# A change to a kernel

A Trainium2 kernel in Tile for eight cores. Each change is traced through the code before it is run; then its result is given, and at the end why.

## The inputs

From the reference program:

~~~python
kernel_name = 'mk_xattn_ffn_d1_seqx_r8_c86f24'
~~~

The reference program's inputs, by name, type and shape, before any split over the cores:

~~~text
x: bfloat16 [16, 128, 256]
ctx_1024: bfloat16 [16, 128, 128]
fside_BxSx2_0: bfloat16 [16, 128, 2]
L0_xattn_Wq: bfloat16 [256, 256]
L0_xattn_Wkv: bfloat16 [128, 512]
L0_xattn_Wout: bfloat16 [256, 256]
L0_xattn_bout: bfloat16 [256]
L0_ffn_gate_w: bfloat16 [256, 8]
L0_ffn_gate_b: bfloat16 [8]
L0_ffn_w1: bfloat16 [8, 256, 1024]
L0_ffn_b1: bfloat16 [8, 1024]
L0_ffn_w2: bfloat16 [8, 1024, 256]
L0_ffn_b2: bfloat16 [8, 256]
~~~

## The kernel

This version passes the check below.

~~~python
import numpy as np
import ml_dtypes
import concourse.bass as bass
import concourse.tile as tile
from concourse import mybir
BF = mybir.dt.bfloat16
F32 = mybir.dt.float32
I32 = mybir.dt.int32
I16 = mybir.dt.int16
U32 = mybir.dt.uint32
ACTF = mybir.ActivationFunctionType
ALU = mybir.AluOpType
ENG = mybir.EngineType
ALL = ("core_a", "core_b", "hbm")
T = 256
OFF = 256
BOUT = 8
def input_shard_spec():
    return {
        "x": (ALL, None, None),
        "ctx_1024": (ALL, None, None),
        "fside_BxSx2_0": (ALL, None, None),
    }
def _constants():
    p = np.arange(128)
    ident = np.eye(128)
    before = (p[:, None] < p[None, :]).astype(np.float64) - OFF * ident
    hsel = (p[:, None] // 8 == np.arange(16)[None, :]).astype(np.float64)
    headmask = ((p[:, None] % 32) // 8 == np.arange(4)[None, :]).astype(np.float64)
    cb = np.concatenate([ident, before, hsel, headmask], axis=1).astype(ml_dtypes.bfloat16)
    expand = np.zeros((16, 2, 2, 128))
    for c in range(2):
        for b in range(2):
            for d in range(128):
                pf = (d % 8) // 2
                sign = 1.0 if c == 0 or d % 2 == 1 else -1.0
                expand[c * 8 + b * 4 + pf, c, b, d] = sign
    expand = expand.reshape(16, 512).astype(ml_dtypes.bfloat16)
    turn = np.zeros((2, 2, 4, 2))
    turn[0, :, :, 0] = 1.0 / (2 * np.pi)
    turn[0, :, :, 1] = 0.01 / (2 * np.pi)
    turn[1, 0] = 0.25
    cf = np.concatenate([turn.reshape(-1), np.arange(8), [-0.5, -0.5]])
    cf = np.broadcast_to(cf, (128, cf.size)).astype(np.float32)
    cf = np.ascontiguousarray(cf).view(ml_dtypes.bfloat16)
    return np.ascontiguousarray(np.concatenate([cf, cb], axis=1)), expand
def kernel(tc, ins, outs):
    nc = tc.nc
    out = outs[0]
    cb_np, ex_np = _constants()
    cb_d = nc.inline_tensor(cb_np, name="const_bf")
    ex_d = nc.inline_tensor(ex_np, name="const_ex")
    mm = nc.tensor.matmul
    V, S, P, G = nc.vector, nc.scalar, nc.tensor, nc.gpsimd
    with (
        tc.sbuf_pool(name="sb", bufs=1) as sb,
        tc.sbuf_pool(name="wk", bufs=2) as wk,
        tc.psum_pool(name="pb", bufs=2) as pbig,
        tc.psum_pool(name="pq", bufs=2) as pq,
        tc.psum_pool(name="pm0", bufs=1) as pm0,
        tc.psum_pool(name="pm1", bufs=1) as pm1,
        tc.manual_schedule(engines={ENG.PE, ENG.Activation, ENG.DVE, ENG.Pool, ENG.SP}),
    ):
        def m0(shape, name, dtype=F32):
            return pm0.tile(shape, dtype, name=name, tag="m0")
        def big(shape, name, dtype=F32):
            return pbig.tile(shape, dtype, name=name, tag="big")
        def m1(shape, name, dtype=F32):
            return pm1.tile(shape, dtype, name=name, tag="m1")
        warm_t = sb.tile([128, 512], BF, name="warm_t")
        V.memset(warm_t[:], 0.0)
        x = sb.tile([128, 2, 256], BF, name="x")
        nc.sync.dma_start(out=x[:], in_=ins["x"].rearrange("b p d -> p b d"))
        pos = sb.tile([128, 4], BF, name="pos")
        nc.sync.dma_start(out=pos[:].rearrange("p (b q) -> p b q", b=2),
                          in_=ins["fside_BxSx2_0"].rearrange("b p d -> p b d"))
        cb = sb.tile([128, 84 + 276], BF, name="cb")
        nc.sync.dma_start(out=cb[:], in_=cb_d[:, :])
        wq = sb.tile([128, 2, 256], BF, name="wq")
        nc.sync.dma_start(out=wq[:], in_=ins["L0_xattn_Wq"].rearrange("(c p) n -> p c n", p=128))
        wkv = sb.tile([128, 512], BF, name="wkv")
        nc.sync.dma_start(out=wkv[:], in_=ins["L0_xattn_Wkv"][:, :])
        ctx = sb.tile([128, 2, 128], BF, name="ctx")
        nc.sync.dma_start(out=ctx[:], in_=ins["ctx_1024"].rearrange("b p d -> p b d"))
        ex = sb.tile([16, 2, 2, 128], BF, name="ex")
        nc.sync.dma_start(out=ex[:].rearrange("p a b d -> p (a b d)"), in_=ex_d[:, :])
        wo = sb.tile([128, 2, 256], BF, name="wo")
        nc.sync.dma_start(out=wo[:], in_=ins["L0_xattn_Wout"].rearrange("(c p) n -> p c n", p=128))
        ones = sb.tile([128, 128], BF, name="ones")
        G.memset(ones[:], 1.0)
        b1 = sb.tile([128, 128], BF, name="b1")
        G.memset(b1[:], 0.0)
        b2 = sb.tile([128, 256], BF, name="b2")
        G.memset(b2[:], 0.0)
        vaug = sb.tile([128, 2, 32, 9], BF, name="vaug")
        V.memset(vaug[:, :, :, 8:9], 1.0)
        gw = sb.tile([128, 2, 8], BF, name="gw")
        gb = sb.tile([128, 8], BF, name="gb")
        boc = sb.tile([128, 2], BF, name="boc")
        G.dma_start(out=gw[:], in_=ins["L0_ffn_gate_w"].rearrange("(c p) n -> p c n", p=128))
        G.dma_start(out=boc[:], in_=ins["L0_xattn_bout"].rearrange("(c p) -> p c", p=128))
        G.dma_start(out=gb[:], in_=ins["L0_ffn_gate_b"][:].unsqueeze(0).to_broadcast([128, 8]))
        G.dma_start(out=b2[BOUT:BOUT + 1, :], in_=ins["L0_xattn_bout"][:].unsqueeze(0))
        nc.sync.dma_start(out=b1[0:64, :], in_=ins["L0_ffn_b1"].rearrange("e (c f) -> (e c) f", f=128))
        nc.sync.dma_start(out=b2[0:8, :], in_=ins["L0_ffn_b2"][:, :])
        w1 = sb.tile([128, 8, 2, 1024], BF, name="w1")
        w2 = sb.tile([128, 8, 8, 256], BF, name="w2")
        for e in range(8):
            nc.sync.dma_start(out=w1[:, e], in_=ins["L0_ffn_w1"][e].rearrange("(c p) f -> p c f", p=128))
            nc.sync.dma_start(out=w2[:, e], in_=ins["L0_ffn_w2"][e].rearrange("(c p) d -> p c d", p=128))
        turn_m = cb[:, 0:32].bitcast(F32)
        turn_a = cb[:, 32:64].bitcast(F32)
        iota8 = cb[:, 64:80].bitcast(F32)
        mhalf = cb[:, 80:84].bitcast(F32)
        ident = cb[:, 84:212]
        before = cb[:, 212:340]
        hsel = cb[:, 340:356]
        hmask = cb[:, 356:360]
        def warm(n, alloc):
            w_p = alloc([128, 512], "w_p")
            for _ in range(n):
                mm(w_p[:], lhsT=warm_t[:, 0:128], rhs=warm_t[:], start=True, stop=True)
        junk = sb.tile([128, 4], F32, name="junk")
        S.activation(out=junk[:, 0:1], in_=warm_t[:, 0:1], func=ACTF.Sin)
        warm(6, m0)
        st = sb.tile([128, 2, 6], F32, name="st")
        mv = sb.tile([128, 2, 2], F32, name="mv")
        rstd = sb.tile([128, 2], F32, name="rstd")
        xn = sb.tile([128, 2, 256], BF, name="xn")
        for b in range(2):
            V.bn_stats(out=st[:, b], in_=x[:, b])
        for b in range(2):
            V.bn_aggr(out=mv[:, b], in_=st[:, b])
        u = sb.tile([128, 16], F32, name="u")
        ui = sb.tile([128, 16], I32, name="ui")
        V.tensor_tensor(out=u[:].rearrange("p (c q f) -> p c q f", c=2, q=4),
                        in0=pos[:].unsqueeze(1).unsqueeze(3).to_broadcast([128, 2, 4, 2]),
                        in1=turn_m.rearrange("p (c q f) -> p c q f", c=2, q=4), op=ALU.mult)
        G.tensor_scalar(out=rstd[:], in0=mv[:, :, 1], scalar1=1e-5, scalar2=None, op0=ALU.add)
        G.tensor_tensor(out=rstd[:], in0=rstd[:], in1=mhalf, op=ALU.pow)
        V.tensor_tensor(out=u[:], in0=u[:], in1=turn_a, op=ALU.add)
        V.tensor_copy(out=ui[:], in_=u[:])
        V.tensor_tensor(out=u[:], in0=u[:], in1=ui[:], op=ALU.subtract)
        V.scalar_tensor_tensor(out=u[:], in0=u[:], scalar=0.5, in1=u[:], op0=ALU.is_gt, op1=ALU.subtract)
        wqs = sb.tile([128, 2, 128, 2], BF, name="wqs")
        wks = sb.tile([128, 128, 2], BF, name="wks")
        wqv = wq[:].rearrange("p c (n t) -> p c n t", t=2)
        wkv_ = wkv[:, 0:256].rearrange("p (n t) -> p n t", t=2)
        cs = sb.tile([128, 16], BF, name="cs")
        for t in range(2):
            S.copy(out=wqs[:, :, :, t], in_=wqv[:, :, :, 1 - t])
        xT = sb.tile([128, 2, 2, 128], BF, name="xT")
        xT_p = m1([128, 4, 128], "xT_p", BF)
        for b in range(2):
            for c in range(2):
                P.transpose(xT_p[:, 2 * b + c], x[:, b, c * 128:(c + 1) * 128], ident)
        S.activation(out=cs[:], in_=u[:], func=ACTF.Sin, scale=-6.283184)
        gmid_p = m0([128, 8], "gmid_p")
        for c in range(2):
            mm(gmid_p[:], lhsT=ones[:], rhs=gw[:, c], start=c == 0, stop=c == 1)
        cm = sb.tile([128, 8], F32, name="cm")
        V.tensor_scalar(out=cm[:], in0=gmid_p[:], scalar1=1.0 / 256, scalar2=None, op0=ALU.mult)
        for t in range(2):
            G.tensor_copy(out=wks[:, :, t], in_=wkv_[:, :, 1 - t])
        hm4 = sb.tile([128, 4, 128], BF, name="hm4")
        G.tensor_copy(out=hm4[:], in_=hmask.unsqueeze(2).to_broadcast([128, 4, 128]))
        bor = sb.tile([128, 2, 128], BF, name="bor")
        G.tensor_copy(out=bor[:], in_=boc[:].unsqueeze(2).to_broadcast([128, 2, 128]))
        brow = sb.tile([128, 128], BF, name="brow")
        G.tensor_copy(out=brow[:], in_=ident[:, BOUT:BOUT + 1].to_broadcast([128, 128]))
        iota = sb.tile([128, 2 * T], I16, name="iota")
        G.iota(iota[:], pattern=[[1, 2 * T]], base=-OFF, channel_multiplier=0)
        slots = sb.tile([128, T], BF, name="slots")
        G.tensor_copy(out=slots[:], in_=iota[:, 0:T])
        wqsf = wqs[:].rearrange("p c n t -> p c (n t)")
        wksf = wks[:].rearrange("p n t -> p (n t)")
        for b in range(2):
            V.tensor_scalar(out=xn[:, b], in0=x[:, b], scalar1=mv[:, b, 0:1], scalar2=rstd[:, b:b + 1],
                            op0=ALU.subtract, op1=ALU.mult)
        gwf = sb.tile([128, 2, 8], F32, name="gwf")
        gwp = sb.tile([128, 2, 2, 8], BF, name="gwp")
        warm(2, big)
        csT_p = m0([16, 128], "csT_p", BF)
        P.transpose(csT_p[:], cs[:], ident)
        csT = sb.tile([16, 128], BF, name="csT")
        S.copy(out=csT[:], in_=csT_p[:])
        xnT = sb.tile([128, 2, 2, 128], BF, name="xnT")
        xnT_p = [pbig.tile([128, 2, 128], BF, name=f"xnT_p{b}", tag="big") for b in range(2)]
        ctxT = sb.tile([128, 2, 128], BF, name="ctxT")
        tab = sb.tile([128, 2, 2, 128], BF, name="tab")
        for c in range(2):
            P.transpose(xnT_p[0][:, c], xn[:, 0, c * 128:(c + 1) * 128], ident)
        V.tensor_copy(out=xnT[:, 0], in_=xnT_p[0][:])
        V.tensor_copy(out=xT[:].rearrange("p b c t -> p (b c t)"), in_=xT_p[:].rearrange("p a t -> p (a t)"))
        ctxT_p = m0([128, 2, 128], "ctxT_p", BF)
        for b in range(2):
            P.transpose(ctxT_p[:, b], ctx[:, b], ident)
        S.copy(out=ctxT[:], in_=ctxT_p[:])
        tab_t = pbig.tile([128, 2, 512], F32, name="tab_p", tag="big")
        tab_p = [tab_t[:, b, 0:256].rearrange("p (c t) -> p c t", c=2) for b in range(2)]
        for c in range(2):
            mm(tab_p[0][:, c], lhsT=ex[:, c, 0], rhs=csT[:], start=True, stop=True)
        S.copy(out=tab[:, :, 0], in_=tab_p[0])
        for c in range(2):
            P.transpose(xnT_p[1][:, c], xn[:, 1, c * 128:(c + 1) * 128], ident)
        V.tensor_copy(out=xnT[:, 1], in_=xnT_p[1][:])
        warm(1, m0)
        for c in range(2):
            mm(tab_p[1][:, c], lhsT=ex[:, c, 1], rhs=csT[:], start=True, stop=True)
        S.copy(out=tab[:, :, 1], in_=tab_p[1])
        S.activation(out=junk[:, 1:2], in_=warm_t[:, 0:1], func=ACTF.Exp)
        rot = [[sb.tile([128, 2, 128], BF, name=f"rot{b}{c}") for c in range(2)] for b in range(2)]
        bd = [[sb.tile([128, 4, 128], BF, name=f"bd{b}{c}") for c in range(2)] for b in range(2)]
        pt = [[sb.tile([128, 16, 128], BF, name=f"pt{b}{c}") for c in range(2)] for b in range(2)]
        sq = [[sb.tile([128, 2, 128], BF, name=f"sq{b}{c}") for c in range(2)] for b in range(2)]
        qkp = {}
        def project(b, c):
            qk_p = qkp[b, c] = pq.tile([128, 2, 2, 128], F32, name="qk_p", tag="qk")
            for s, wq_ in enumerate((wq[:], wqsf)):
                for kc in range(2):
                    mm(qk_p[:, s, 0], lhsT=wq_[:, kc, c * 128:(c + 1) * 128], rhs=xnT[:, b, kc],
                       start=kc == 0, stop=kc == 1)
            for s, wk_ in enumerate((wkv[:, 0:256], wksf)):
                mm(qk_p[:, s, 1], lhsT=wk_[:, c * 128:(c + 1) * 128], rhs=ctxT[:, b], start=True, stop=True)
        rt = {}
        def rope_mult(b, c):
            t1 = rt[b, c] = wk.tile([128, 2, 2, 128], BF, name="t1")
            V.tensor_tensor(out=t1[:], in0=qkp[b, c][:],
                            in1=tab[:, :, b].unsqueeze(2).to_broadcast([128, 2, 2, 128]), op=ALU.mult)
        def rope_add(b, c):
            t1 = rt[b, c]
            V.tensor_tensor(out=rot[b][c][:], in0=t1[:, 0], in1=t1[:, 1], op=ALU.add)
        def rope_spread(b, c):
            V.tensor_tensor(out=bd[b][c][:], in0=rot[b][c][:, 0].unsqueeze(1).to_broadcast([128, 4, 128]),
                            in1=hm4[:], op=ALU.mult)
            G.tensor_tensor(out=sq[b][c][:], in0=rot[b][c][:], in1=rot[b][c][:], op=ALU.mult)
        def scores(i):
            b, c, g2 = i // 4, i // 2 % 2, i % 2
            s_p = pbig.tile([128, 2, 512], F32, name="s_p", tag="big")
            for gg in range(2):
                g = 2 * g2 + gg
                mm(s_p[:, gg], lhsT=rot[b][c][32 * g:32 * g + 32, 1],
                   rhs=bd[b][c][32 * g:32 * g + 32].rearrange("p j t -> p (j t)"), start=True, stop=True)
            S.activation(out=pt[b][c][:, 8 * g2:8 * g2 + 8].rearrange("p h t -> p (h t)"),
                         in_=s_p[:].rearrange("p a n -> p (a n)"), func=ACTF.Exp, scale=float(1.0 / np.sqrt(8.0)))
        def value_projection(b):
            v_p = m1([128, 256], "v_p")
            mm(v_p[:], lhsT=ctxT[:, b], rhs=wkv[:, 256:512], start=True, stop=True)
            return v_p
        def value_copy(b, v_p):
            V.tensor_copy(out=vaug[:, b, :, 0:8], in_=v_p[:].rearrange("p (h d) -> p h d", d=8))
        project(0, 0)
        rope_mult(0, 0)
        rope_add(0, 0)
        project(0, 1)
        woT_p = m1([128, 2, 2, 128], "woT_p", BF)
        for c in range(2):
            for i in range(2):
                P.transpose(woT_p[:, c, i], wo[:, i, c * 128:(c + 1) * 128], ident)
        warm(5, m0)
        woT = sb.tile([128, 2, 256], BF, name="woT")
        S.copy(out=woT[:].rearrange("p c n -> p (c n)"), in_=woT_p[:].rearrange("p c i n -> p (c i n)"))
        V.tensor_tensor(out=gwf[:], in0=gw[:], in1=cm[:].unsqueeze(1).to_broadcast([128, 2, 8]), op=ALU.subtract)
        rope_spread(0, 0)
        V.tensor_copy(out=gwp[:, 0], in_=gwf[:])
        scores(0)
        rope_mult(0, 1)
        V.tensor_tensor(out=gwp[:, 1], in0=gwf[:], in1=gwp[:, 0], op=ALU.subtract)
        rope_add(0, 1)
        rope_spread(0, 1)
        scores(1)
        project(1, 0)
        v_p = value_projection(0)
        warm(1, m0)
        scores(2)
        scores(3)
        project(1, 1)
        rope_mult(1, 0)
        value_copy(0, v_p)
        rope_add(1, 0)
        rope_spread(1, 0)
        wgp = sb.tile([128, 2, 2, 8], BF, name="wgp")
        wg_p = m1([128, 2, 8], "wg_p")
        for i in range(2):
            k = 0
            for hl in range(2):
                for c in range(2):
                    mm(wg_p[:, i], lhsT=woT[:, c, i * 128:(i + 1) * 128], rhs=gwp[:, hl, c], start=k == 0, stop=k == 3)
                    k += 1
        V.tensor_copy(out=wgp[:, 0], in_=wg_p[:])
        V.tensor_tensor(out=wgp[:, 1], in0=wg_p[:], in1=wgp[:, 0], op=ALU.subtract)
        scores(4)
        rope_mult(1, 1)
        v_p = value_projection(1)
        scores(5)
        rope_add(1, 1)
        x2, ap, att, aT = [], {}, {}, {}
        xn2 = [sb.tile([128, 256], BF, name=f"xn2_{b}") for b in range(2)]
        eg = [sb.tile([128, 2, 16], BF, name=f"eg{b}") for b in range(2)]
        wt = [sb.tile([128, 2], F32, name=f"wt{b}") for b in range(2)]
        lgs = {}
        x2s = sb.tile([128, 2, 256], F32, name="x2s")
        def values(b, c, alloc=m0):
            a_p = ap[b, c] = alloc([128, 16, 9], "a_p")
            for h in range(16):
                mm(a_p[:, h], lhsT=pt[b][c][:, h], rhs=vaug[:, b, 16 * c + h], start=True, stop=True)
        def weigh_values(b, c):
            a_p = ap[b, c]
            rec = wk.tile([128, 16], F32, name="rec")
            V.reciprocal(out=rec[:], in_=a_p[:, :, 8])
            att[b, c] = wk.tile([128, 16, 8], BF, name="att")
            V.tensor_tensor(out=att[b, c][:], in0=a_p[:, :, 0:8], in1=rec[:].unsqueeze(2).to_broadcast([128, 16, 8]),
                            op=ALU.mult)
        def turned(b, c):
            aT_p = m1([128, 128], "aT_p", BF)
            P.transpose(aT_p[:], att[b, c][:].rearrange("p h d -> p (h d)"), ident)
            aT[b, c] = wk.tile([128, 128], BF, name="aT")
            V.tensor_copy(out=aT[b, c][:], in_=aT_p[:])
        def base(b):
            x2t = pq.tile([128, 264], F32, name=f"x2_{b}", tag="qk")
            x2.append(x2t[:, 0:256])
            lgs[b] = x2t[:, 256:264]
            mm(x2[b], lhsT=ident, rhs=x[:, b], start=True, stop=False, skip_group_check=True)
            mm(x2[b], lhsT=brow[:], rhs=b2[:], start=False, stop=False, skip_group_check=True)
        def gate_base(b):
            for hl in range(2):
                for c in range(2):
                    for l in (xT[:, b, c], bor[:, c]):
                        mm(lgs[b], lhsT=l, rhs=gwp[:, hl, c], start=False, stop=False, skip_group_check=True)
        def project_out(b, c):
            mm(x2[b], lhsT=aT[b, c][:], rhs=wo[:, c], start=False, stop=c == 1, skip_group_check=True)
        def gate_out(b, c):
            for hl in range(2):
                mm(lgs[b], lhsT=aT[b, c][:], rhs=wgp[:, hl, c], start=False, stop=c == 1 and hl == 1,
                   skip_group_check=True)
        tmp = {}
        def norm(b):
            st2 = wk.tile([128, 6], F32, name="st2")
            mv2 = wk.tile([128, 2], F32, name="mv2")
            rs2 = wk.tile([128, 1], F32, name="rs2")
            nm2 = wk.tile([128, 1], F32, name="nm2")
            V.bn_stats(out=st2[:], in_=x2[b])
            V.bn_aggr(out=mv2[:], in_=st2[:])
            G.tensor_scalar(out=rs2[:], in0=mv2[:, 1:2], scalar1=1e-5, scalar2=None, op0=ALU.add)
            G.tensor_tensor(out=rs2[:], in0=rs2[:], in1=mhalf[:, 0:1], op=ALU.pow)
            tmp[b] = mv2, rs2, nm2
        def gate(b):
            mv2, rs2, nm2 = tmp[b]
            lg = wk.tile([128, 8], F32, name="lg")
            V.scalar_tensor_tensor(out=lg[:], in0=lgs[b], scalar=rs2[:], in1=gb[:], op0=ALU.mult, op1=ALU.add)
            top = wk.tile([128, 8], F32, name="top")
            V.max(out=top[:], in_=lg[:])
            tix = wk.tile([128, 8], U32, name="tix")
            V.max_index(out=tix[:], in_max=top[:], in_values=lg[:])
            tmp[b] = mv2, rs2, nm2, top, tix
        def choose(b):
            tix = tmp[b][4]
            i8 = iota8.unsqueeze(1).to_broadcast([128, 2, 8])
            t2 = tix[:, 0:2].unsqueeze(2).to_broadcast([128, 2, 8])
            V.tensor_tensor(out=eg[b][:, :, 0:8], in0=i8, in1=t2, op=ALU.is_equal)
            V.tensor_tensor(out=eg[b][:, :, 8:16], in0=i8, in1=t2, op=ALU.is_gt)
        def normalise(b):
            mv2, rs2, nm2, top, _ = tmp[b]
            G.tensor_scalar(out=nm2[:], in0=mv2[:, 0:1], scalar1=-1.0, scalar2=rs2[:], op0=ALU.mult, op1=ALU.mult)
            S.activation(out=xn2[b][:], in_=x2[b], func=ACTF.Identity, scale=rs2[:], bias=nm2[:])
            S.copy(out=x2s[:, b], in_=x2[b])
        def weigh_experts(b):
            top = tmp[b][3]
            dl = wk.tile([128, 1], F32, name="dl")
            G.tensor_tensor(out=dl[:], in0=top[:, 0:1], in1=top[:, 1:2], op=ALU.subtract)
            th = wk.tile([128, 1], F32, name="th")
            S.activation(out=th[:], in_=dl[:], func=ACTF.Tanh, scale=0.5)
            G.tensor_scalar(out=wt[b][:, 0:1], in0=th[:], scalar1=0.5, scalar2=0.5, op0=ALU.mult, op1=ALU.add)
            G.tensor_scalar(out=wt[b][:, 1:2], in0=th[:], scalar1=-0.5, scalar2=0.5, op0=ALU.mult, op1=ALU.add)
        values(0, 0)
        rope_spread(1, 1)
        scores(6)
        value_copy(1, v_p)
        weigh_values(0, 0)
        base(0)
        gate_base(0)
        turned(0, 0)
        values(0, 1)
        weigh_values(0, 1)
        scores(7)
        gate_out(0, 0)
        project_out(0, 0)
        warm(1, m0)
        turned(0, 1)
        values(1, 0)
        weigh_values(1, 0)
        base(1)
        gate_base(1)
        gate_out(0, 1)
        project_out(0, 1)
        norm(0)
        S.activation(out=junk[:, 2:3], in_=warm_t[:, 0:1], func=ACTF.Gelu_apprx_tanh)
        values(1, 1, big)
        turned(1, 0)
        weigh_values(1, 1)
        gate_out(1, 0)
        project_out(1, 0)
        turned(1, 1)
        gate_out(1, 1)
        project_out(1, 1)
        gate(0)
        warm(6, big)
        norm(1)
        choose(0)
        normalise(0)
        mk0 = sb.tile([128, 16], BF, name="mk0")
        G.tensor_tensor(out=mk0[:], in0=eg[0][:, 0], in1=eg[0][:, 1], op=ALU.add)
        rk_p = m0([128, 32], "rk_p")
        mm(rk_p[:, 16:32], lhsT=ones[:], rhs=mk0[:], start=True, stop=False, skip_group_check=True)
        mm(rk_p[:, 8:16], lhsT=ones[:], rhs=mk0[:, 0:8], start=False, stop=False, skip_group_check=True)
        mm(rk_p[:, 0:8], lhsT=before, rhs=mk0[:, 0:8], start=False, stop=False, skip_group_check=True)
        gate(1)
        choose(1)
        normalise(1)
        for k in range(2):
            mm(rk_p[:, 16:32], lhsT=ones[:], rhs=eg[1][:, k], start=False, stop=False, skip_group_check=True)
            mm(rk_p[:, 8:16], lhsT=before, rhs=eg[1][:, k, 0:8], start=False, stop=k == 1, skip_group_check=True)
        for b in range(2):
            weigh_experts(b)
        warm(1, big)
        y_p = [pq.tile([128, 2, T], F32, name=f"y_p{i}", tag="qk") for i in range(2)]
        for i in range(2):
            mm(y_p[i][:].rearrange("p c t -> p (c t)"), lhsT=warm_t[:, 0:128], rhs=warm_t[:], start=True, stop=True)
        cnt = sb.tile([1, 16], I32, name="cnt")
        V.tensor_scalar(out=cnt[:], in0=rk_p[0:1, 16:32], scalar1=1.0, scalar2=None, op0=ALU.max)
        rk = sb.tile([128, 32], F32, name="rk")
        V.tensor_copy(out=rk[:], in_=rk_p[:])
        bas = sb.tile([1, 8], I32, name="bas")
        V.tensor_copy(out=bas[:], in_=rk_p[0:1, 24:32])
        n_of, b_of = {}, {}
        why = "a count of tokens lies in 1..256 and a start in 0..512 by construction"
        def load_counts(q):
            for eng, name in ((ENG.DVE, "dve"), (ENG.PE, "pe"), (ENG.Activation, "act")):
                _, vals = nc.values_load_multi_w_load_instructions(
                    cnt[0:1, 4 * q:4 * q + 4], engines=[eng], min_val=1, max_val=T,
                    skip_runtime_bounds_check_because=why)
                for i, v in enumerate(vals):
                    n_of[name, 4 * q + i] = v
            _, vals = nc.values_load_multi_w_load_instructions(
                bas[0:1, 4 * q:4 * q + 4], engines=[ENG.Activation], min_val=0, max_val=2 * T,
                skip_runtime_bounds_check_because=why)
            for i, v in enumerate(vals):
                b_of[4 * q + i] = v
        yT = [sb.tile([128, 3 * T], BF, name=f"yT{c}") for c in range(2)]
        hs, xs, sels = {}, {}, {}
        def select(e):
            n = n_of["dve", e]
            r1, r2 = V.shape_register(2 * e), V.shape_register(2 * e + 1)
            V.move_shape([r1, r2], [[(1, n)], [(1, n), (T, 2)]])
            sels[e] = wk.tile([128, 2, T], BF, name="sel", bufs=3)
            for b in range(2):
                V.tensor_scalar(out=sels[e][:, b].shape_from_register(r1), in0=slots[:].shape_from_register(r1),
                                scalar1=rk[:, 8 * b + e:8 * b + e + 1], scalar2=None, op0=ALU.is_equal)
        def gather(e):
            n = n_of["pe", e]
            r2 = V.shape_register(2 * e + 1)
            p1, p2, p3, p4 = (P.shape_register(4 * e + i) for i in range(4))
            P.move_shape([p1, p2, p3, p4], [[(1, n)], [(0, n), (1, 2)], [(1, n), (T, 2)], [(0, n)]])
            g_p = m0([128, 2, T], "g_p")
            for c in range(2):
                for b in range(2):
                    mm(g_p[:, c].shape_from_register(p1), lhsT=xn2[b][:, c * 128:(c + 1) * 128],
                       rhs=sels[e][:, b].shape_from_register(p1), start=b == 0, stop=b == 1)
            xs[e] = wk.tile([128, 2, T], BF, name="xs")
            V.tensor_copy(out=xs[e][:].shape_from_register(r2), in_=g_p[:].shape_from_register(r2))
        def first(e, half):
            p1, p2, p3, _ = (P.shape_register(4 * e + i) for i in range(4))
            a1 = S.shape_register(e)
            if half == 0:
                S.move_shape([a1], [[(1, n_of["act", e]), (T, 4)]])
                hs[e] = wk.tile([128, 8, T], BF, name="hs")
            h_p = pbig.tile([128, 4, T], F32, name="h_p", tag="big")
            for q in range(2):
                k = 8 * e + 4 * half + 2 * q
                mm(h_p[:, 2 * q:2 * q + 2].shape_from_register(p3), lhsT=b1[:],
                   rhs=ident[:, k:k + 2].unsqueeze(2).to_broadcast([128, 2, T]).shape_from_register(p2),
                   start=True, stop=False, skip_group_check=True)
            for f4 in range(4):
                fc = 4 * half + f4
                for c in range(2):
                    mm(h_p[:, f4].shape_from_register(p1), lhsT=w1[:, e, c, fc * 128:(fc + 1) * 128],
                       rhs=xs[e][:, c].shape_from_register(p1), start=False, stop=c == 1, skip_group_check=True)
            S.activation(out=hs[e][:, 4 * half:4 * half + 4].shape_from_register(a1),
                         in_=h_p[:].shape_from_register(a1), func=ACTF.Gelu_apprx_tanh)
        def second(e):
            p1, p4 = P.shape_register(4 * e), P.shape_register(4 * e + 3)
            yo = [y_p[e % 2][:, 0], y_p[e % 2][:, 1]] if e < 7 else [y_p[1][:, 0], y_p[0][:, 1]]
            for c in range(2):
                mm(yo[c].shape_from_register(p1), lhsT=b2[:, c * 128:(c + 1) * 128],
                   rhs=ident[:, e:e + 1].to_broadcast([128, T]).shape_from_register(p4),
                   start=True, stop=False, skip_group_check=True)
                for fc in range(8):
                    mm(yo[c].shape_from_register(p1), lhsT=w2[:, e, fc, c * 128:(c + 1) * 128],
                       rhs=hs[e][:, fc].shape_from_register(p1), start=False, stop=fc == 7, skip_group_check=True)
                if e == 7:
                    S.copy(out=yT[c][:, bass.ds(b_of[e], T)], in_=yo[c])
            if e < 7:
                for c in (1, 0):
                    S.copy(out=yT[c][:, bass.ds(b_of[e], T)], in_=yo[c])
        ct = sb.tile([128, 4, 2, 128], BF, name="ct")
        A = sb.tile([128, 2, 2, 2 * T], BF, name="A")
        sk = sb.tile([128, 2, 2], F32, name="sk")
        prod = sb.tile([128, 2, 2, 8], F32, name="prod")
        srk = sb.tile([128, 2, 8], F32, name="srk")
        def slot_ids():
            G.tensor_tensor(out=srk[:], in0=rk[:, 0:16].rearrange("p (b e) -> p b e", b=2),
                            in1=rk[:, 24:32].unsqueeze(1).to_broadcast([128, 2, 8]), op=ALU.add)
            for b in range(2):
                G.tensor_tensor(out=prod[:, b], in0=eg[b][:, :, 0:8],
                                in1=srk[:, b].unsqueeze(1).to_broadcast([128, 2, 8]), op=ALU.mult)
            V.reduce_sum(out=sk[:], in_=prod[:], axis=mybir.AxisListType.X)
        def weigh(b):
            for k in range(2):
                V.tensor_scalar(out=A[:, b, k], in0=iota[:], scalar1=sk[:, b, k:k + 1],
                                scalar2=wt[b][:, k:k + 1], op0=ALU.is_equal, op1=ALU.mult)
        def combine_tile(s):
            ct_p = m1([128, 2, 128], "ct_p")
            for b in range(2):
                for k in range(2):
                    mm(ct_p[:, b], lhsT=A[:, b, k, s * 128:(s + 1) * 128], rhs=ident, start=k == 0, stop=k == 1)
            V.tensor_copy(out=ct[:, s], in_=ct_p[:])
        y = [[sb.tile([128, 2, 128], BF, name=f"y{h}{c}") for c in range(2)] for h in range(2)]
        def turn_back(half, cs=(0, 1)):
            yp_t = pbig.tile([128, 2, 8, 128], BF, name="yp", tag="big")
            yp = yp_t[:, :, 0:2]
            for c in cs:
                for s in range(2):
                    P.transpose(yp[:, c, s], yT[c][:, (2 * half + s) * 128:(2 * half + s + 1) * 128], ident)
                V.tensor_copy(out=y[half][c][:], in_=yp[:, c])
        def combine(half, c):
            for b in range(2):
                for s in range(2):
                    mm(o_p[c][:, b], lhsT=ct[:, 2 * half + s, b], rhs=y[half][c][:, s],
                       start=half == 0 and b == 0 and s == 0, stop=half == 1 and s == 1, skip_group_check=True)
        load_counts(0)
        select(0)
        select(1)
        gather(0)
        for e in range(8):
            first(e, 0)
            if e == 1:
                load_counts(1)
            if e < 7:
                gather(e + 1)
            if e < 6:
                select(e + 2)
            if e == 1:
                slot_ids()
            if e in (2, 3):
                weigh(e - 2)
            if e == 6:
                combine_tile(3)
            first(e, 1)
            if e:
                second(e - 1)
            if e in (4, 5, 6):
                combine_tile(e - 4)
        second(7)
        turn_back(0)
        warm(1, m0)
        o_p = [m0([128, 2, 128], "o_p0"), m1([128, 2, 128], "o_p1")]
        o = sb.tile([128, 2, 256], BF, name="o")
        turn_back(1)
        for c in range(2):
            combine(0, c)
        for c in range(2):
            combine(1, c)
            V.tensor_tensor(out=o[:, :, c * 128:(c + 1) * 128], in0=o_p[c][:], in1=x2s[:, :, c * 128:(c + 1) * 128],
                            op=ALU.add)
        ev = [sb.tile([128, 8, 256], BF, name=f"ev{b}") for b in range(2)]
        with tc.collective(replica_groups=[list(range(8))], shared_outs=[ev[0][:], ev[1][:]], sems=2) as cc:
            for b in range(2):
                cc.remote_dma_broadcast_einops(ev[b][:], o[:, b], remote_sem=cc.sems[b], repeat="R p f -> S p R f")
            for b in range(2):
                cc.wait_inc(cc.sems[b], 16, acquire=[ev[b][:]])
        for b in range(2):
            nc.sync.dma_start(out=out.rearrange("(r b) p d -> b p r d", b=2)[b], in_=ev[b][:])
~~~

## The check

Each version is built for the chip and then run in the instruction-level simulator with its race detector on. The run must end, and the outputs must be finite and agree with the reference within bounds. A version can fail by a data race, a semaphore race, a deadlock, NaN or inf, wrong values, a read of memory that it has not written, or a refusal by the build. The simulator fills memory that was never written with NaN and refuses most reads of bytes that still belong to an earlier tile. Tile gives a tile its slot at its first write; tiles of one tag take their slots in the order in which the code first writes them, while other ready work may be reordered; a deadlock over slots is found when the kernel is built. The race detector takes semaphore waits and drains, with what follows from them, as order. Queue order serves between TensorE's matmuls and transposes, except in the row-tile case below; on another engine it does not order a compute instruction's write after an earlier compute instruction's read, whatever the distance. It also counts as data races, when nothing orders them, two engines on one PSUM bank and 32-partition quadrant, reads included; two matmuls from different row tiles of one tiling mode into one bank and quadrant; and two Pool instructions in which different Q7 cores both read or both write the same 16 partitions, the cores being counted from each operand's start partition. A wait on an engine's compute instruction covers its earlier compute instructions. Most reads of SBUF or PSUM bytes last written under another tensor's name are refused, padding included.

## Change 1, to the kernel above

~~~diff
--- before.py
+++ after.py
@@ -287,13 +287,13 @@
                 for c in range(2):
                     mm(wg_p[:, i], lhsT=woT[:, c, i * 128:(i + 1) * 128], rhs=gwp[:, hl, c], start=k == 0, stop=k == 3)
                     k += 1
-        V.tensor_copy(out=wgp[:, 0], in_=wg_p[:])
-        V.tensor_tensor(out=wgp[:, 1], in0=wg_p[:], in1=wgp[:, 0], op=ALU.subtract)
         scores(4)
         rope_mult(1, 1)
-        v_p = value_projection(1)
+        V.tensor_copy(out=wgp[:, 0], in_=wg_p[:])
         scores(5)
         rope_add(1, 1)
+        V.tensor_tensor(out=wgp[:, 1], in0=wg_p[:], in1=wgp[:, 0], op=ALU.subtract)
+        warm(1, m0)
         x2, ap, att, aT = [], {}, {}, {}
         xn2 = [sb.tile([128, 256], BF, name=f"xn2_{b}") for b in range(2)]
         eg = [sb.tile([128, 2, 16], BF, name=f"eg{b}") for b in range(2)]
@@ -374,33 +374,32 @@
             G.tensor_scalar(out=wt[b][:, 1:2], in0=th[:], scalar1=-0.5, scalar2=0.5, op0=ALU.mult, op1=ALU.add)
         values(0, 0)
         rope_spread(1, 1)
+        v_p = value_projection(1)
         scores(6)
+        weigh_values(0, 0)
+        for b in range(2):
+            base(b)
+            gate_base(b)
         value_copy(1, v_p)
-        weigh_values(0, 0)
-        base(0)
-        gate_base(0)
         turned(0, 0)
         values(0, 1)
         weigh_values(0, 1)
         scores(7)
         gate_out(0, 0)
         project_out(0, 0)
-        warm(1, m0)
         turned(0, 1)
         values(1, 0)
         weigh_values(1, 0)
-        base(1)
-        gate_base(1)
+        S.activation(out=junk[:, 2:3], in_=warm_t[:, 0:1], func=ACTF.Gelu_apprx_tanh)
+        values(1, 1, big)
         gate_out(0, 1)
         project_out(0, 1)
+        weigh_values(1, 1)
         norm(0)
-        S.activation(out=junk[:, 2:3], in_=warm_t[:, 0:1], func=ACTF.Gelu_apprx_tanh)
-        values(1, 1, big)
         turned(1, 0)
-        weigh_values(1, 1)
+        turned(1, 1)
         gate_out(1, 0)
         project_out(1, 0)
-        turned(1, 1)
         gate_out(1, 1)
         project_out(1, 1)
         gate(0)
@@ -489,7 +488,7 @@
                          in_=h_p[:].shape_from_register(a1), func=ACTF.Gelu_apprx_tanh)
         def second(e):
             p1, p4 = P.shape_register(4 * e), P.shape_register(4 * e + 3)
-            yo = [y_p[e % 2][:, 0], y_p[e % 2][:, 1]] if e < 7 else [y_p[1][:, 0], y_p[0][:, 1]]
+            yo = [y_p[e % 2][:, 0], y_p[e % 2][:, 1]] if e < 7 else [y_p[1][:, 0], m1([128, T], "y_q")[:]]
             for c in range(2):
                 mm(yo[c].shape_from_register(p1), lhsT=b2[:, c * 128:(c + 1) * 128],
                    rhs=ident[:, e:e + 1].to_broadcast([128, T]).shape_from_register(p4),
@@ -525,13 +524,11 @@
                     mm(ct_p[:, b], lhsT=A[:, b, k, s * 128:(s + 1) * 128], rhs=ident, start=k == 0, stop=k == 1)
             V.tensor_copy(out=ct[:, s], in_=ct_p[:])
         y = [[sb.tile([128, 2, 128], BF, name=f"y{h}{c}") for c in range(2)] for h in range(2)]
-        def turn_back(half, cs=(0, 1)):
-            yp_t = pbig.tile([128, 2, 8, 128], BF, name="yp", tag="big")
-            yp = yp_t[:, :, 0:2]
-            for c in cs:
-                for s in range(2):
-                    P.transpose(yp[:, c, s], yT[c][:, (2 * half + s) * 128:(2 * half + s + 1) * 128], ident)
-                V.tensor_copy(out=y[half][c][:], in_=yp[:, c])
+        def turn_back(half, c, alloc):
+            yp = alloc([128, 2, 128], f"yp{half}{c}", BF)
+            for s in range(2):
+                P.transpose(yp[:, s], yT[c][:, (2 * half + s) * 128:(2 * half + s + 1) * 128], ident)
+            V.tensor_copy(out=y[half][c][:], in_=yp[:])
         def combine(half, c):
             for b in range(2):
                 for s in range(2):
@@ -561,13 +558,14 @@
             if e in (4, 5, 6):
                 combine_tile(e - 4)
         second(7)
-        turn_back(0)
-        warm(1, m0)
-        o_p = [m0([128, 2, 128], "o_p0"), m1([128, 2, 128], "o_p1")]
+        turn_back(0, 0, big)
+        turn_back(0, 1, big)
+        turn_back(1, 0, m0)
         o = sb.tile([128, 2, 256], BF, name="o")
-        turn_back(1)
-        for c in range(2):
-            combine(0, c)
+        o_p = [big([128, 2, 128], f"o_p{c}") for c in range(2)]
+        combine(0, 0)
+        turn_back(1, 1, m1)
+        combine(0, 1)
         for c in range(2):
             combine(1, c)
             V.tensor_tensor(out=o[:, :, c * 128:(c + 1) * 128], in0=o_p[c][:], in1=x2s[:, :, c * 128:(c + 1) * 128],
~~~

### Trace

**Step 1. The hunks in order.**
- Hunk 1: the two `wgp` copies out of `wg_p` (tag m1) move between `scores(4)` and the `x2` set-up. `value_projection(1)` leaves this place and a `warm(1, m0)` is added.
- Hunk 2: `value_projection(1)` (m1) goes after `rope_spread(1, 1)`. Both `base`/`gate_base` pairs (tag qk) go after `weigh_values(0, 0)`. `value_copy(1, v_p)` follows them. The Gelu load, `values(1, 1, big)`, `weigh_values(1, 1)` and `turned(1, 1)` move earlier, and one `warm` is dropped.
- Hunk 3: for expert 7, the second half of `yo` becomes a new m1 tile `y_q` of [128, 256] F32, in place of `y_p[0][:, 1]`.
- Hunk 4: `turn_back` takes one `c` and an allocator, and its tile is [128, 2, 128] BF.
- Hunk 5: the tail uses big, big, m0 and m1 for the four transposed tiles, and big for both `o_p`.

**Step 2. Tag m1 through hunks 1 and 2.** With one slot, each tile's last read must come before the next tile's first write. In code order these are:
- `v_p`(0), read by `value_copy(0, v_p)` before the `wg_p` matmuls.
- `wg_p`, read by the copy after `rope_mult(1, 1)` and by the subtract after `rope_add(1, 1)`.
- `v_p`(1), written after `values(0, 0)` and read by `value_copy(1, v_p)`.
- `aT_p`(0,0) in `turned(0, 0)`, which follows that copy.

The four `aT_p` tiles are each copied out inside `turned`. No release lies behind the write that needs it, so no cycle arises here.

**Step 3. Tag qk.** There are two slots, and the order is project(0,0), (0,1), (1,0), (1,1), `x2_0`, `x2_1`. Are (1,0) and (1,1) free when both bases run back to back? Their only readers are `rope_mult(1, 0)` and `rope_mult(1, 1)`, both earlier in the code. Both slots are available.

On the bits: `base(b)` opens with `start=True`, which clears the whole bank. `lgs[b]`, columns 256 to 263, is first written with `start=False` onto clear bits and overwrites. The Trainium skill's PSUM page gives exactly that behaviour. `x2_1` is in another bank, so `base(1)` does not clear the bits of `x2_0`.

**Step 4. Tags m0 and big, and the `wk` tiles, in hunk 2.** `warm(1, m0)` is followed by `a_p`(0,0), read in `weigh_values(0, 0)` before `values(0, 1)`. (0,1) is read before `values(1, 0)`. `a_p`(1,1) is in big, after `scores(7)`, and `weigh_values(1, 1)` reads it before `warm(6, big)`.

`att` has two slots. (1,0) takes the slot of (0,0), already transposed. (1,1) takes the slot of (0,1), and `turned(0, 1)` comes earlier.

`aT` has two slots as well. `turned(1, 0)` and `turned(1, 1)` now both come before `gate_out(1, 0)`. The old occupants are read by `project_out(0, 0)` and `project_out(0, 1)`, both before `turned(1, 0)`. Both new tiles therefore live together in two slots, and this is enough.

**Step 5. Data readiness in hunk 2.** `values(1, 0)` reads `vaug[:, 1]`, written by `value_copy(1, v_p)` earlier. `values(1, 1)` reads `pt[1][1]`, from scores 6 and 7, both earlier. `scores(6)` needs `bd[1][1]`, and `rope_spread(1, 1)` still precedes it. `gate_out` reads `wgp`, filled in hunk 1. `norm(0)` follows `project_out(0, 1)`. The last Exp is issued before the moved Gelu activation. The reordered part holds.

**Step 6. The new `y_q`: who writes its bytes?** The line is `[y_p[1][:, 0], m1([128, T], "y_q")[:]]`. The slot was last held by `ct_p` from `combine_tile(2)`, at e = 6: [128, 2, 128] F32, that is 1024 bytes per partition. `y_q` is 256 × 4 = 1024 bytes too, so it lies on the same bytes. `ct_p` was read by `V.tensor_copy(out=ct[:, s], in_=ct_p[:])`, so the slot is released and there is no deadlock.

The writers of `y_q` at c = 1 are the bias matmul into `yo[c].shape_from_register(p1)` and eight matmuls into the same shape. `p1` is `[(1, n)]` with `n = n_of["pe", 7]`. Only columns 0 to n − 1 are written.

The reader is `S.copy(out=yT[c][:, bass.ds(b_of[e], T)], in_=yo[c])`, which carries no register shape and takes all 256 columns.

**Step 7. Does something fill columns n to 255?** For the `y_p` tiles, the line `mm(y_p[i][:].rearrange("p c t -> p (c t)"), lhsT=warm_t[:, 0:128], rhs=warm_t[:], start=True, stop=True)` writes all 512 columns with zeros under their own name. That is what makes the full-width copies of experts 0 to 6, and of `y_p[1][:, 0]` for expert 7, legal. `y_q` has no such line: it is created inside `second(7)`, and its first write is the bias matmul of width n.

How large is n? 256 tokens each choose two of eight experts, so the counts sum to 512 and the mean is 64. The copy is covered only if n = 256, which means every token choosing expert 7. With n near 64, columns 64 to 255, some 768 bytes per partition, are still `ct_p`'s.

**Step 8. Does it matter that the tail is useless?** The tail of expert 7 lands in `yT` from `b_of[7] + n` = 512 upward. `turn_back` reads only columns 0 to 511. The stale values, finite sums from `combine_tile`, would therefore never reach the output. The check, however, refuses most reads of bytes last written under another tensor's name, whatever becomes of the value. The copy at c = 1 is such a read on every schedule.

**Step 9. The tail, hunks 4 and 5.** `yp00` and `yp01` take the two big slots after the last `h_p` tiles, which the Gelu activations of `first(7, ·)` have read. `yp10` takes m0 after `g_p`(7), which `gather` copied out. `yp11` takes m1 after the `S.copy` of `y_q`. `o_p0` is first written in `combine(0, 0)`, in the slot of `yp00`, and `o_p1` in `combine(0, 1)`, in the slot of `yp01`; both were copied to `y` by VectorE before.

Each `o_p` is in its own bank, with one `start=True` at b = 0, s = 0; later columns overwrite on clear bits. The transposes write all 256 BF columns that their copy reads, and output and input are both bf16. These hunks build and hold.

**Step 10. Banks and build.** Big has 2 × 2 banks, qk has 2, m0 and m1 one each: 8 in all, and no tile grows a tag. While ScalarE copies `y_p[1][:, 0]`, TensorE writes `y_q` in the bank of m1, so they do not collide. Nothing printed suggests a build refusal.

**Step 11. Weighing.** The reorderings close, and so do the tag sequences. One fault remains and is independent of schedule: the full-width copy of `y_q`, of which only n columns are written. The forecast is that the simulator stops at `S.copy` for e = 7, c = 1, on bytes still belonging to `ct_p`.

Verdict before the run: it reads memory that it has not written, or goes out of bounds (chance of passing: 4 in 100).

### Result

The version read memory that it had not written, or went out of bounds.

~~~text
concourse.bass_interp.WorkerFailure: Worker process crashed during simulation: 1 (exit code 1), 2 (exit code 1), 3 (exit code 1), 4 (exit code 1), 5 (exit code 1), 6 (exit code 1), 7 (exit code 1), 8 (exit code 1)
Worker 1 raised RuntimeError: Attempt to read data for psum tensor y_q_1317 (id: 73) accessed memory that's potentially conflicting with
- ct_p_1259 (line 69, id: 70)
(The other workers' errors are in this exception's `raised`, and on stderr.)
~~~

## Trying a fix

Steps 6 to 8 found it: `y_q_1317` is the tile that the c = 1 `S.copy` of expert 7 reads at full width, and `ct_p_1259` still owns columns n to 255. The repair writes all 256 columns under the name `y_q`.

~~~diff
--- before.py
+++ after.py
@@ -490,4 +490,6 @@
             p1, p4 = P.shape_register(4 * e), P.shape_register(4 * e + 3)
             yo = [y_p[e % 2][:, 0], y_p[e % 2][:, 1]] if e < 7 else [y_p[1][:, 0], m1([128, T], "y_q")[:]]
+            if e == 7:
+                mm(yo[1], lhsT=warm_t[:, 0:128], rhs=warm_t[:, 0:T], start=True, stop=True)
             for c in range(2):
                 mm(yo[c].shape_from_register(p1), lhsT=b2[:, c * 128:(c + 1) * 128],
~~~

The zero matmul is the first write of `y_q` and covers all 256 columns; the bias matmul with `start=True` then overwrites n of them in queue order, so the full copy reads only `y_q`. The m1 slot is already released by the copy of `ct_p`, and no space is added. The remaining risk is a fault in the tail, where the `yp` and `o_p` tiles look complete and free of cycles. Chance of passing: 92 in 100.

The patched version passed the check.

The run confirms that a full-width zero fill under `y_q`'s own name ends the refused read, and that the tail's new tiles pass this check; the patched version was not run on a chip. The patch cures the fault, since the copy now reads defined bytes. It adds one 256-column matmul and gives up no part of the change. `g_p` and `h_p` are read through register shapes, so they need no such fill.

## Why change 1 failed

The rule comes from the check: most reads of bytes last written under another tensor's name are refused, this `S.copy` among them, whether or not the value is used later. Before the change the same copy read `y_p[0][:, 1]`, which the 512-column zero matmul into `y_p[i]` had filled under its own name.

By the code only the checker objects to the failing version: the tail lands in `yT` from column 512 upward, and `turn_back` reads columns 0 to 511. A chip would copy stale sums to columns that nothing reads, so the zero fill of the patch would change no output there (not run).

The trace in hindsight. Steps 6 and 7 decided it: matmuls of width n, a 256-column copy, and no zero fill for `y_q`. Step 8 rightly kept the unused tail apart from the refused read. The recounts hold: 1024 bytes, a mean of 64, 768 bytes of tail at n = 64, and 8 banks. The patched version keeps the reordering and the new tail, and its pass supports steps 2 to 5, 9 and 10 together as far as this check goes.

To carry over. When a change gives an accumulator a fresh PSUM tile, compare the width that the register-shaped matmuls write with the width that the copy reads, and look for the full-width fill that the old tile had. Where the copy is wider, either fill the rest under the new tile's own name or narrow the copy to the width written.
